# A change to a kernel

A Trainium2 kernel in raw Bass. Each change is traced through the code before it is run; then its result is given, and at the end why.

## The inputs

From the reference program:

~~~python
kernel_name = 'mk_gnn_preln_d4_gnn_r16_a962d7'
~~~

The reference program's inputs, by name, type and shape:

~~~text
x: float32 [6250, 128]
src: int32 [100000]
dst: int32 [100000]
edge_attr_3: float32 [100000, 3]
L0_gnn_W1: float32 [128, 128]
L0_gnn_b1: float32 [128]
L0_gnn_W2: float32 [128, 128]
L0_gnn_b2: float32 [128]
L2_gnn_W: float32 [128, 128]
L2_gnn_b: float32 [128]
L3_gnn_W1: float32 [131, 128]
L3_gnn_b1: float32 [128]
L3_gnn_W2: float32 [128, 128]
L3_gnn_b2: float32 [128]
L3_gnn_gamma: float32 [128]
L3_gnn_beta: float32 [128]
~~~

## The kernel

This version passes the check below. Parts that the changes do not touch are left out, as marked.

~~~python
import math
import concourse.bass as bass
from concourse import mybir
from contextlib import ExitStack
P = 128
N_NODES = 6250
N_EDGES = 100000
D_EDGE = 3
TILES = 4
CHUNK = TILES * P
CHUNKS = math.ceil(N_EDGES / CHUNK)
DST_ROW = CHUNK // 2
# ... lines 13 to 15 left out
NB = math.ceil(BLOCKS / GROUP) * GROUP
GROUPS = NB // GROUP
STEPS = CHUNKS + BLOCKS - 1
RING = 7
LAG = 3
PIECES = 4
PIECE = NB // PIECES
# ... lines 23 to 25 left out
LONG = 12
HOTS = 4
LOADED = 8
CAPS = 8
CAP_DIM = P // CAPS
# ... lines 31 to 37 left out
CONV1, CONV2, CAPS1, CAPS2, CAPS3, MEAN, EDGE = range(7)
PASSES = range(7)
GATHERS = (CONV1, CONV2, CAPS1, MEAN, EDGE)
SLOTS = {CONV1: FAR, CONV2: FAR, CAPS1: RING, CAPS2: RING, CAPS3: RING, MEAN: FAR, EDGE: FAR}
def uses_before(p, j, kind):
    return sum(CHUNKS // SLOTS[g] for g in kind if g < p and j < SLOTS[g])
def tiles_before(p, j):
    ends = sum((CHUNKS - 1) % SLOTS[g] == j for g in GATHERS if g < p)
    return uses_before(p, j, GATHERS) * TILES - ends * (TILES - LAST_TILES)
def build(nc, x_in, src_in, dst_in, dst_rows_in, row_last_in, last_row_in, last_col_in, attr_rows, w1, b1, w2, b2, w_mean, b_mean,
# ... lines 48 to 54 left out
    with ctx:
# ... lines 56 to 59 left out
        def sem(name):
            return ctx.enter_context(nc.semaphore(name))
        x = sb("x", [P, NB, P])
        h = sb("h", [P, NB, P])
        acc = sb("acc", [P, NB, P])
        u_parts = sb("u_parts", [P, NB, 3, P], bf16)
# ... lines 66 to 100 left out
        before = sb("before", [P, 2, 256])
# ... lines 102 to 139 left out
        share_p = [beside[:, 3 * P + i * TILES * CAPS:3 * P + (i + 1) * TILES * CAPS] for i in range(2)]
        caps_p = ps_c[:, 0:GROUP * CAPS]
# ... lines 142 to 149 left out
        tables = {p: nc.dram_tensor(f"table{p}", [NB * P, P], fp32, kind="Internal").ap() for p in GATHERS}
# ... lines 151 to 224 left out
        h_in = [sem(f"h_in{q}") for q in range(PIECES)]
# ... lines 226 to 230 left out
        root_out = sem("root_out")
        moments_ready = sem("moments_ready")
        blocks_normed = sem("blocks_normed")
        squared = sem("squared")
        caps_summed = sem("caps_summed")
# ... lines 236 to 241 stand in the diff
        x_flat, h_flat, acc_flat = (buf[:, :, :].rearrange("p b f -> p (b f)") for buf in (x, h, acc))
        sums_in = {CONV1: acc_flat, CONV2: h_flat, CAPS1: x_flat, CAPS2: x_flat, CAPS3: x_flat,
                   MEAN: acc_flat, EDGE: acc_flat}
        parts_flat = u_parts[:, :, :, :].rearrange("p b k f -> p (b k f)")
        WE_attr_flat = WE_attr[:, :, :].rearrange("k t f -> k (t f)")
        ENGINE = mybir.EngineType
# ... lines 248 to 262 left out
        class Step:
            def __init__(self, s0, k, at):
                self.s0, self.k, self.at = s0, k, at
                self.fixed = isinstance(s0, int)
# ... lines 267 to 270 left out
            def in_rounds(self, each, c):
                c += self.k // UNROLL * each
                if self.fixed:
# ... lines 274 to 289 left out
        def over_steps(eng, engine, body, lag, unroll=UNROLL, fixed=1, reach=None, ends=0, tables=True,
                       before=None, behind=None, tail=True):
            reach = lag if reach is None else reach
            window = UNROLL * max(1, math.ceil(reach / UNROLL))
            def values(s0, n):
                return chunks_of(engine, s0, n) if tables else None
            def one_tail(one, k, chunks, reach=window):
                s = steps_from(eng, STEPS, k + 1)[k]
                one(s, STEPS + k, lambda d, k=k: chunks[reach + k - d], lambda d, k=k: d > k)
            def rounds(s0, k0, n, back):
                left = max([one[1] for one in (before, behind) if one is not None], default=0)
                old = isinstance(s0, int) and s0 < left
                past = UNROLL * math.ceil(left / UNROLL)
                old_chunks = values(STEPS - past, past) if old else None
                chunks = values(s0 - back if back else s0, back + n)
                for k, s in enumerate(steps_from(eng, s0, n)):
                    if old and before is not None and s + 0 < before[1]:
                        one_tail(before[0], s + 0, old_chunks, past)
                    body(s, k0 + k, lambda d, k=k: chunks[back + k - d], lambda d, s=s: not s.fixed or s + 0 >= d)
                    if old and behind is not None and s + 0 < behind[1]:
                        one_tail(behind[0], s + 0, old_chunks, past)
            heads = next(n for n in range(max(fixed, window // UNROLL, math.ceil(lag / UNROLL)), STEPS)
                         if (STEPS - (n + ends) * UNROLL) % unroll == 0)
            for head in range(heads):
                rounds(head * UNROLL, head * UNROLL, UNROLL, min(head * UNROLL, window))
            with eng.Fori(0, (STEPS - (heads + ends) * UNROLL) // unroll) as g:
                rounds(g * unroll + heads * UNROLL, heads * UNROLL, unroll, window)
            for end in range(ends):
                s0 = STEPS - (ends - end) * UNROLL
                rounds(s0, s0, UNROLL, window)
            if lag and tail:
                chunks = values(STEPS - window, window)
                for k in range(lag):
                    one_tail(body, k, chunks)
        def on(k, age):
            return (k - age) % UNROLL == 0
        def blocks_at(eng, s, age, chunk):
            at = s.back(age)
            first = block_of(at, chunk(age))
            return ds(first if at.fixed else eng.snap(first), GROUP)
        def starts(s, age):
            return s.fixed and s + 0 == age
        assert GROUPS % 2 == 1 and UNROLL % HOTS == 0
        messages_at = [msg[:, i, :] for i in range(3)] + [before[:, :, :].rearrange("p g n -> p (g n)")]
        caps_cols = [ps_c[:, q * PIECE * CAPS:(q + 1) * PIECE * CAPS] for q in range(PIECES)]
        assert PIECES * PIECE * CAPS <= 512 and PIECES == 4
# ... lines 336 to 342 stand in the diff
                for n, a in ((1, CAPS1), (2, CAPS2), (3, CAPS3)):
                    for q in range(PIECES):
# ... lines 345 to 361 stand in the diff
                messages_at[buf].rearrange("p (c d) -> p c d", d=CAP_DIM),
                ring_flat[:, ds(ring_at(chunk), TILES * P)].rearrange("p (c d) -> p c d", d=CAP_DIM),
                shares.unsqueeze(2).to_broadcast([P, TILES * CAPS, CAP_DIM]), ALU.mult)
        hot_pairs = [hots[:, i, :, :] for i in range(HOTS)] + \
            [w[:, i, :, :].rearrange("p t f -> p (t f)").bitcast(bf16).rearrange("p (i n) -> p i n", i=2)
# ... lines 367 to 372 left out
        LOOP_FROM = PIECE_HEAD * UNROLL
        def hots_there(s, n):
            at = s + 0 if s.fixed else LOOP_FROM + s.k
            used = (n - 1) * (STEPS // LOADED + (at % LOADED >= STEPS % LOADED))
            count = 16 * (at // LOADED + 1 + used)
            return count if s.fixed else s.at((LOADED, count - 16 * LOOP_FROM // LOADED))
# ... lines 379 to 381 left out
        def piece(buf, q):
            return buf[:, q * PIECE:(q + 1) * PIECE]
        def group_block(buf, g, t):
            return buf[:, ds(g * GROUP, GROUP), :][:, t, :]
# ... lines 386 to 389 left out
        def near(b):
            half, at = divmod(b, NB // 2)
            place = acc[:, :, :].rearrange("p b f -> p (b f)") if half == 0 else \
                tmp.rearrange("p b f -> p (b f)")
            return place[:, at * DST_ROW:(at + 1) * DST_ROW].bitcast(i32)
        SPLIT_ORDER = sorted(((i, q) for i in range(3) for q in range(PIECES)),
                             key=lambda iq: (2 * iq[0] + iq[1], -iq[0]))
        PART_ORDER = [iq for iq in SPLIT_ORDER if iq[0] < 2]
# ... lines 398 to 407 left out
        def _(sp):
# ... lines 409 to 422 left out
            def load_attr(half, which):
                sp.dma_start(attr[:, half * RING * P:(half + 1) * RING * P],
                             attr_rows[ds(which, 1), :, :].rearrange("h k n -> (h k) n"))\
                  .then_inc(attr_in[half], 16)
            for half in range(FAR // RING):
                load_attr(half, half)
            sp.wait_ge(tabs_ready, 1)
            for p in PASSES:
                loads = p in (CAPS2, CAPS3)
                if p in (CONV1, MEAN):
                    source = acc if p == CONV1 else h
                    for i, (g0, g1) in enumerate(CUTS):
# ... lines 435 to 437 left out
                        elif g1 <= NORM_GROUPS:
# ... lines 439 to 443 left out
                if p == CAPS1:
                    sp.wait_ge(rows_stored, 16 * WINDOWS * 2)
                    for q in range(PIECES):
                        b0, b1 = q * PIECE, min((q + 1) * PIECE, BLOCKS)
# ... lines 448 to 467 left out
                def keys_of(c0, n):
                    return nc.values_load_multi_w_load_instructions(
                        key_row[0:1, ds(c0, n)], engines=[ENGINE.SP], min_val=0,
                        max_val=STEPS - 1, skip_runtime_bounds_check_because=BY_TABLE)[1]
                def far_round(q, first, last=False, p=p):
                    c0 = q * FAR
                    for half in range(2):
                        frees = not first or half
                        if frees:
                            keys = keys_of(c0 + (half - 1) * RING, RING)
                        if p == EDGE:
                            sp.wait_ge(attr_in[half], q * 16 + 16)
                            sp.sem_inc(attr_there, RING)
                        for j in range(RING):
                            publish(half * RING + j, q, last)
                            if frees:
                                free(keys[j], None, None)
                        if p == EDGE and frees and not (last and half):
                            load_attr(1 - half, q * 2 + (1 + half))
                def round_of(q, first, last=False, p=p, loads=loads):
# ... lines 488 to 490 left out
                    for j in range(RING):
# ... lines 492 to 494 left out
                        if loads:
# ... lines 496 to 499 left out
                            elif p == CAPS3 or j >= RING - LAG:
# ... lines 501 to 528 left out
            for g0, g1 in CUTS:
                sp.wait_ge(out_ready, g1)
                sp.dma_start(out.rearrange("p (b f) -> p b f", f=P)[:, g0 * GROUP:g1 * GROUP, :],
                             acc[:, g0 * GROUP:g1 * GROUP, :]).then_inc(stored, 16)
            sp.wait_ge(stored, 16 * len(CUTS))
        @block.gpsimd
        def _(pool):
# ... lines 536 to 559 left out
                      .then_inc(near_in[q], 16)
            pool.wait_ge(src_loaded, 16)
            def messages(m, past=None):
                G = STEPS * (CAPS1 + m)
                def body(s, k, chunk, have):
                    if have(0):
# ... lines 566 to 577 stand in the diff
                    nc.gpsimd.tensor_tensor(to, sums_out[k % len(sums_out)], to, ALU.add)\
                      .then_inc(step_added, 1)
                def make(s, k, chunk):
                    if k % 2 == 0:
                        at = k % HOTS
                        pool.wait_ge(exp_inverted, s + (G + 2))
                        pool.wait_ge(msg_ready, s + (G - 2))
                        nc.gpsimd.tensor_tensor(
                            prob_n[:, at:at + 2, :].rearrange("p i (t c) -> p (i t) c", c=CAPS),
                            prob[:, at:at + 2, :].rearrange("p i (t c) -> p (i t) c", c=CAPS),
                            psums[:, at:at + 2, :].rearrange("p i t -> p (i t)").unsqueeze(2)
                            .to_broadcast([P, 2 * TILES, CAPS]), ALU.mult).then_inc(share_ready, 2)
                    if m == 1 and s.fixed and s + 0 < 2:
                        pool.wait_ge(step_summed, s + (G - 1))
                    else:
# ... lines 593 to 599 stand in the diff
                slots = SLOTS[p]
                if before_this:
                    pool.wait_ge(slot_free, before_this)
                if p in (CONV1, MEAN):
                    pool.wait_ge(table_stored, 16 * len(CUTS) * (1 if p == CONV1 else 2))
# ... lines 605 to 616 left out
            for g in range(GROUPS):
                pool.wait_ge(out_scaled, g + 1)
                at = slice(g * GROUP, (g + 1) * GROUP)
                nc.gpsimd.tensor_tensor(acc[:, at, :], acc[:, at, :], h[:, at, :], ALU.add).then_inc(out_ready, 1)
        @block.tensor
        def _(pe):
# ... lines 623 to 670 left out
            def sum_step(s, k, p, rows, sums=ps_sum, read=step_added, hots_of=None):
                pe.wait_ge(hot_ready, s + (1 + STEPS * p))
                if not (s.fixed and s + STEPS * p < len(sums)):
                    pe.wait_ge(read, s + (STEPS * p + 1 - len(sums)))
                for t in range(TILES):
                    last = nc.tensor.matmul(sums[k % len(sums)][:, 0:P], lhsT=(onehot[:, k % HOTS, :, :] if hots_of is None else hots_of)[:, t, :],
                                            rhs=rows(t), start=(t == 0), stop=(t == TILES - 1))
                last.then_inc(step_summed, 1)
            def plain_pass(p, m, weights):
                product_age = 6 if p == MEAN else 5
                def body(s, k, chunk, have):
# ... lines 682 to 693 left out
                over_steps(pe, ENGINE.PE, body, 9 if p == MEAN else product_age, reach=0)
            def caps_pass(n, p, past=None):
                G = STEPS * p
                lag = SUM_LAG[p]
                back = 1 if p == CAPS1 else 0
# ... lines 699 to 706 stand in the diff
                                last = nc.tensor.transpose(ps_t[k % 2][:, t * P:(t + 1) * P],
                                                           hots[:, k % HOTS, 0, t * P:(t + 1) * P],
                                                           ident16[:, :])
                            last.then_inc(turned, 1)
                        else:
# ... lines 712 to 726 left out
                    if have(lag):
                        if p == CAPS2 and s.fixed and s + 0 < lag + 2:
# ... lines 729 to 735 left out
                over_steps(pe, ENGINE.PE, body, lag, LOADED, PIECE_HEAD if n else 1,
                           before=past if p == CAPS2 else None, behind=past if p == CAPS3 else None,
                           tail=p == CAPS3)
                return body, lag
            def edge_pass():
                G = STEPS * EDGE
                def body(s, k, chunk, have):
# ... lines 743 to 755 left out
                over_steps(pe, ENGINE.PE, body, 8, reach=2)
# ... lines 757 to 761 left out
            pe.wait_ge(part_out, len(PART_ORDER))
            pe.wait_ge(rest_out, len(PART_ORDER))
            past = caps_pass(0, CAPS1)
            past = caps_pass(1, CAPS2, past)
            caps_pass(2, CAPS3, past)
# ... lines 767 to 769 left out
        def _(act):
            roots = [0]
            def root(buf):
                roots[0] += 1
                act.wait_ge(root_in, roots[0])
                nc.scalar.activation(buf, buf, ACT.Sqrt).then_inc(root_out, 1)
            def copy_turned(s, m, age):
# ... lines 777 to 780 left out
                nc.scalar.activation(win_t.rearrange("p t f -> p (t f)"), ps_a[:, :], ACT.Copy)\
                  .then_inc(win_copied, UNROLL)
            def copy_rows(s, age):
# ... lines 784 to 787 left out
                nc.scalar.activation(row_t.rearrange("p t f -> p (t f)"), ps_c[:, :], ACT.Copy)\
# ... lines 789 to 805 left out
            def plain_pass(p, m):
                def rows_of(q, win):
                    return tables[q].rearrange("(b p) f -> p b f", p=P)[:, win, :]
                def body(s, k, chunk, have):
# ... lines 810 to 816 left out
                    if p != CONV1 and on(k, 9) and have(9):
# ... lines 818 to 823 left out
                        norm_window(s, m - 1, 9, (acc if p == CONV2 else h)[:, win, :], win, ACT.Relu)
                        if p == CONV2:
                            act.wait_ge(win_normed, s.back(9) + UNROLL)
                            nc.scalar.activation(win_sq.rearrange("p t f -> p (t f)"),
                                                 win_h.rearrange("p t f -> p (t f)"), ACT.Square)\
# ... lines 829 to 844 left out
                over_steps(act, ENGINE.Activation, body, {CONV1: 9, CONV2: 11, MEAN: 11}[p])
# ... lines 846 to 857 left out
                for t in range(GROUP):
                    last = nc.scalar.activation(group_block(to, g, t), group_block(source, g, t), func,
                                                bias=group_block(shift_cols, g, t),
                                                scale=group_block(rstd_cols, g, t))
                last.then_inc(blocks_normed, 1)
# ... lines 863 to 894 stand in the diff
                            if n:
                                act.wait_ge(caps_normed, PIECES * (n - 1) + q + 1)
                            else:
                                act.wait_ge(h_in[q], 16)
                        else:
                            act.wait_ge(rest_out, len(PART_ORDER) * n + PART_ORDER.index((i - 1, q)) + 1)
                        if i < 2:
                            nc.scalar.activation(piece(u_parts, q)[:, :, i, :],
                                                 piece(buf if i == 0 else x, q), ACT.Copy)\
                              .then_inc(part_out, 1)
                        else:
                            nc.scalar.activation(piece(x, q), piece(h, q), ACT.Copy)\
                              .then_inc(acc_started, 1)
# ... lines 908 to 926 left out
            def first_caps(s, k, chunk, have):
                G = STEPS * CAPS1
                if have(0):
                    if not (s.fixed and s + 0 < HOTS):
                        act.wait_ge(hots_saved[k % HOTS], s.in_rounds(16, 0))
                    act.wait_ge(hot_ready, s + (G + 1))
                    nc.scalar.activation(hots[:, k % HOTS, 0, :],
                                         first_hots[k % LOADED].rearrange("p t f -> p (t f)"),
                                         ACT.Copy).then_inc(hot16_ready, 1)
                if have(2):
                    save(s.back(2), k - 2)
                if have(1):
                    act.wait_ge(turned, s + G)
                    nc.scalar.activation(hots[:, (k - 1) % HOTS, 1, :], ps_t[(k - 1) % 2][:, :], ACT.Copy)\
# ... lines 941 to 945 left out
                if s.fixed and s + 0 < STEPS:
                    piece_work(s, CAPS1)
            def later_caps(n, p):
                G = STEPS * p
                def body(s, k, chunk, have):
                    if p == CAPS2 and s.fixed and s + 0 == 2:
# ... lines 952 to 956 left out
                    if have(1):
                        act.wait_ge(logit_ready, s + G)
                        if p == CAPS2 and s.fixed and s + 0 <= 2:
# ... lines 960 to 966 left out
                        nc.scalar.activation(onehot[:, (k - 1) % HOTS, :, :].rearrange("p t f -> p (t f)"),
                                             hot_pairs[hot_pair(n, k - 1)][:, 0, :], ACT.Copy)\
                          .then_inc(hot_ready, 1)
                        if not (s.fixed and s + (LOADED - 1) >= STEPS):
                            act.wait_ge(hot_ready, s + G)
                            load(s.back(1 - LOADED), n, k + LOADED - 1)
                        elif p == CAPS2:
# ... lines 974 to 976 left out
                    if have(4):
                        act.wait_ge(step_summed, s + (G - 3))
                        act.wait_ge(step_added, s + (G - 7))
                        nc.scalar.activation(sums_out[k % len(sums_out)], four_sums[k % len(four_sums)][:, 0:P],
                                             ACT.Copy).then_inc(sum_out, 1)
                    if s.fixed and s + 0 < STEPS:
                        piece_work(s, p)
                return body
            over_steps(act, ENGINE.Activation, first_caps, 2, LOADED, ends=8, tables=False, tail=False)
# ... lines 986 to 989 left out
            over_steps(act, ENGINE.Activation, second_caps, 4, LOADED, PIECE_HEAD, ends=8, tables=False,
                       before=(first_caps, 2), tail=False)
            over_steps(act, ENGINE.Activation, third_caps, 4, LOADED, PIECE_HEAD, ends=8, tables=False,
                       behind=(second_caps, 4))
            caps_root(3, 2)
            for i, (b0, b1) in enumerate(MOMENT_PARTS):
                if i == 2:
                    caps_root(3, 3)
                    norm_groups(x, h, ACT.Relu, 6, NORM_GROUPS)
                root(small[:, 2, b0:b1])
                norms[0] += 1
# ... lines 1001 to 1008 stand in the diff
            norm_groups(h, x, ACT.Relu, 0, GROUPS)
            act.sem_inc(attr_t_ready, STEPS * EDGE)
            act.sem_inc(msg_ready, STEPS)
            G = STEPS * EDGE
            def body(s, k, chunk, have):
                if have(0):
# ... lines 1015 to 1017 left out
                    nc.scalar.activation(attr_t[0:TILES * D_EDGE, k % 2, :],
                                         attr[:, ds((chunk(0) % FAR) * P, P)], ACT.Copy)\
# ... lines 1020 to 1031 left out
            over_steps(act, ENGINE.Activation, body, 11)
            norm_rows(x, acc, groups=0)
            for g in SCALAR_NORMS:
                act.wait_ge(y_in[g // 4], 16)
                norm_group(x, acc, ACT.Identity, g)
        @block.vector
        def _(dve):
            links = [0]
            V = nc.vector
            def link(ins):
                links[0] += 1
                ins.then_inc(chain, 1)
                dve.wait_ge(chain, links[0])
            def each_group(body, first=0):
                with dve.Fori(first, GROUPS) as g:
                    for t in range(GROUP):
                        last = body(g, t)
# ... lines 1049 to 1059 left out
            def moments(buf, g, t):
                return V.bn_stats(group_block(stats, g, t), group_block(buf, g, t))
            norms = [0]
            def layernorm(b0, b1):
                mean_e, var_e, mean_o, var_o = (stats[:, b0:b1, i] for i in (1, 2, 4, 5))
                total, diff, var, rstd, shift = (small[:, i, b0:b1] for i in range(5))
                V.tensor_tensor(total, mean_e, mean_o, ALU.add)
                link(V.tensor_tensor(diff, mean_e, mean_o, ALU.subtract))
                V.tensor_tensor(var, var_e, var_o, ALU.add)
                link(V.tensor_tensor(rstd, diff, diff, ALU.mult))
                link(V.scalar_tensor_tensor(out=diff, in0=rstd, scalar=P / 4.0, in1=var, op0=ALU.mult,
                                            op1=ALU.add))
                V.tensor_scalar(var, diff, 1.0 / P, LN_EPS, ALU.mult, ALU.add).then_inc(root_in, 1)
                root()
                link(V.reciprocal(rstd, var))
# ... lines 1075 to 1087 left out
            def biased(s, m, age, bias):
                product = product_of(s, m, age)
                V.tensor_tensor(product, product, per_feature(bias, GROUP), ALU.add)\
# ... lines 1091 to 1093 left out
            def window_moments(s, m, n, age, rows):
# ... lines 1095 to 1104 left out
                V.tensor_tensor(diff, mean_e, mean_o, ALU.subtract)
                V.tensor_tensor(total, mean_e, mean_o, ALU.add)
                V.tensor_tensor(var, var_e, var_o, ALU.add).then_inc(win_spread, UNROLL)
# ... lines 1108 to 1110 left out
                V.scalar_tensor_tensor(out=diff, in0=square, scalar=P / 4.0, in1=var, op0=ALU.mult,
                                       op1=ALU.add).then_inc(win_mixed, UNROLL)
                dve.wait_ge(win_mixed, done)
                V.tensor_scalar(var, diff, 1.0 / P, LN_EPS, ALU.mult, ALU.add).then_inc(win_var, UNROLL)
# ... lines 1115 to 1122 left out
            def rows(buf, win):
                return per_row(buf[:, win], [P, GROUP, P])
            def hot(s, k, chunk, p):
                row0 = s + 0
                buffers = first_hots if p == CAPS1 else first_hots[0:HOTS]
                if p == CAPS1 and s.fixed and s + 0 < LOADED:
# ... lines 1129 to 1131 left out
                V.scalar_tensor_tensor(out=buffers[k % len(buffers)],
# ... lines 1133 to 1135 left out
                                       op0=ALU.add, op1=ALU.is_equal).then_inc(hot_ready, 1)
# ... lines 1137 to 1147 left out
            def plain_pass(p, window, lag):
                ahead = len(plain_sums) - 1
                def body(s, k, chunk, have):
# ... lines 1151 to 1160 left out
            link(V.tensor_copy(row_last, row_last_i))
            for q in range(GROUPS):
                for b in range(q * GROUP, (q + 1) * GROUP):
                    at = b % PIECE * DST_ROWS
                    last = V.tensor_scalar(less_rows[:, at:at + DST_ROWS], row_last, node_id[:, b:b + 1],
                                           0.0, ALU.is_lt, ALU.add, accum_out=found[:, b:b + 1])
                link(last)
# ... lines 1168 to 1172 left out
            link(V.tensor_scalar(tmp_col[:, :], last_col[:, :], 7, None, ALU.logical_shift_right))
            V.tensor_scalar(low_row[:, :], tmp_row[:, :], float(BLOCKS - 1), None, ALU.min)
            link(V.tensor_scalar(low_col[:, :], tmp_col[:, :], float(BLOCKS - 1), None, ALU.min))
            V.tensor_tensor(key_row[:, :], low_row[:, :], iota[0:1, 0:CHUNKS], ALU.add)
            link(V.tensor_tensor(key_col[:, :], low_col[:, :], iota_c[:, :], ALU.add))
# ... lines 1178 to 1182 left out
            V.scalar_tensor_tensor(out=minus_block[:, :], in0=iota[:, :], scalar=-1.0, in1=ps_a[:, 0:256],
                                   op0=ALU.mult, op1=ALU.add)
            link(V.tensor_scalar(small[:, 6, 0:1], iota[:, 0:1], 1.0, None, ALU.mult))
# ... lines 1186 to 1190 left out
            def nearest(q):
                dve.wait_ge(near_in[q], 16 * GROUP)
                for b in range(q * GROUP, (q + 1) * GROUP):
                    at = b % PIECE * DST_ROW
                    last = V.tensor_scalar(less[:, at:at + DST_ROW], near(b), node_id[:, b:b + 1], 0.0,
                                           ALU.is_lt, ALU.add, accum_out=below[:, b:b + 1])
                link(last)
            def degrees(i, known):
                b0, b1 = DEG_PARTS[i]
                cols = slice(b0 + i, known)
                V.scalar_tensor_tensor(out=first_edge[:, cols], in0=found[:, cols], scalar=float(DST_ROW),
                                       in1=below[:, cols], op0=ALU.mult, op1=ALU.add).then_inc(first_ready, 1)
                part = slice(b0, b1)
                dve.wait_ge(next_first, i + 1)
                link(V.tensor_tensor(deg[:, part], ps_b[:, part], first_edge[:, part], ALU.subtract))
                link(V.tensor_scalar(deg[:, part], deg[:, part], 0.0, None, ALU.max))
                V.tensor_scalar(small[:, 5, part], deg[:, part], 1.0, None, ALU.add).then_inc(root_in, 1)
                V.tensor_scalar(no_edge[:, part], deg[:, part], 0.0, None, ALU.is_equal)
                link(V.tensor_scalar(small[:, 6, part], deg[:, part], 1.0, None, ALU.max))
                V.reciprocal(rdeg[:, part], small[:, 6, part])
            def scaled_rows(i):
                part = slice(*DEG_PARTS[i])
                root()
                link(V.reciprocal(dinv[:, part], small[:, 5, part]))
                for g0, g1 in CUTS[2 * i:2 * i + 2]:
                    cut = slice(g0 * GROUP, g1 * GROUP)
                    dve.wait_ge(blocks_normed, g1)
                    V.tensor_tensor(acc[:, cut, :], h[:, cut, :],
# ... lines 1219 to 1230 left out
            def conv1_window(s, k, chunk, have):
                if on(k, 6) and have(6):
                    win = blocks_at(dve, s, 6, chunk)
                    read_window(s, 0, CONV1, 6,
                                lambda into: V.tensor_tensor(into, acc[:, win, :], rows(dinv_p, win), ALU.mult))
# ... lines 1236 to 1245 left out
            link(V.tensor_copy(iota_p, iota[:, 0:P]))
# ... lines 1247 to 1249 left out
            def conv2_window(s, k, chunk, have):
# ... lines 1251 to 1254 left out
                if on(k, 9) and have(9):
                    win = blocks_at(dve, s, 9, chunk)
                    product = biased(s, 1, 9, B2)
                    V.tensor_tensor(acc[:, win, :], x[:, win, :], product, ALU.add).then_inc(win_out, UNROLL)
                    window_moments(s, 1, 0, 9, acc[:, win, :])
                if on(k, 10) and have(10):
                    window_scales(s, 0, 10, blocks_at(dve, s, 10, chunk))
                if on(k, 11) and have(11):
                    dve.wait_ge(win_squares, s.back(11) + UNROLL)
                    V.tensor_reduce(caps_p,
                                    win_sq.rearrange("p t (c d) -> p (t c) d", d=CAP_DIM), AX, ALU.add)\
                     .then_inc(win_caps_sum, UNROLL)
                if on(k, 12) and have(12):
                    done = s.back(12) + UNROLL
                    cols = caps_p
                    caps = win_h.rearrange("p t (c d) -> p (t c) d", d=CAP_DIM)
                    dve.wait_ge(win_caps_root, done)
                    V.tensor_scalar(cols, cols, 1e-12, None, ALU.max).then_inc(win_caps_max, UNROLL)
                    dve.wait_ge(win_caps_max, done)
                    V.reciprocal(cols, cols).then_inc(win_caps_inv, UNROLL)
                    dve.wait_ge(win_caps_inv, done)
                    V.tensor_tensor(caps, caps, per_row(cols, [P, GROUP * CAPS, CAP_DIM]), ALU.mult)\
# ... lines 1277 to 1283 stand in the diff
                dve.wait_ge(caps_rooted, PIECES * (n - 1) + q + 1)
# ... lines 1285 to 1326 stand in the diff
                    if i == 0:
                        to, rest = piece(x, q), piece(source, q)
                    else:
                        dve.wait_ge(rest_out, len(PART_ORDER) * n + PART_ORDER.index((0, q)) + 1)
                        to, rest = piece(u_parts, q)[:, :, 2, :], piece(x, q)
                    V.tensor_tensor(to, rest, piece(u_parts, q)[:, :, i, :], ALU.subtract)\
                     .then_inc(rest_out, 1)
            def caps_pass(n, p, past=None):
# ... lines 1335 to 1338 left out
                def body(s, k, chunk, have):
                    one, two = (k - near) % 2, (k - far) % 2
                    def sum_exps():
                        dve.wait_ge(prob_ready, s + (G + 1 - far))
                        V.tensor_reduce(psums[:, two, :],
                                        prob[:, two, :].rearrange("p (t c) -> p t c", c=CAPS), AX, ALU.add)\
# ... lines 1345 to 1348 left out
                    def share():
                        dve.wait_ge(exp_inverted, s + (G + 1 - far))
                        V.tensor_tensor(share_p[two].rearrange("p (t c) -> p t c", c=CAPS),
                                        prob[:, two, :].rearrange("p (t c) -> p t c", c=CAPS),
                                        per_row(psums[:, two, :], [P, TILES, CAPS]), ALU.mult)\
                         .then_inc(share_ready, 1)
                    def sum_pair():
                        at = (k - 3) % HOTS
                        dve.wait_ge(prob_ready, s + (G - 1))
                        if p == CAPS2 and s.fixed and s + 0 == 3:
# ... lines 1359 to 1361 left out
                        V.tensor_reduce(psums[:, at:at + 2, :],
                                        prob[:, at:at + 2, :].rearrange("p i (t c) -> p i t c", c=CAPS),
                                        AX, ALU.add).then_inc(exp_summed, 2)
# ... lines 1365 to 1373 left out
                    if have(near):
                        place = ring_at(chunk(near))
                        if not s.fixed:
# ... lines 1377 to 1386 left out
                    if have(near):
# ... lines 1388 to 1390 left out
                        V.tensor_reduce(logit[:, one, :],
                                        zu[:, one, :].rearrange("p (c d) -> p c d", d=CAP_DIM), AX, ALU.add)\
# ... lines 1393 to 1402 left out
                    if s.fixed and s + 0 < STEPS:
                        piece_work(s, p)
                over_steps(dve, ENGINE.DVE, body, lag, LOADED if p == CAPS1 else LONG, PIECE_HEAD - 1 if n else 1,
                           ends=PIECE_TAIL, before=past, tail=p == CAPS3)
                return body, lag
            for done in (zu_ready, logit_ready, msg_ready, share_ready, exp_summed, exp_inverted):
                dve.sem_inc(done, STEPS * CAPS1)
            make_parts(0, h)
            dve.wait_ge(acc_started, PIECES)
# ... lines 1412 to 1428 stand in the diff
            for b in range(NORM_GROUPS * GROUP, NB):
                last = V.tensor_scalar(h[:, b, :], x[:, b, :], small[:, 3, b:b + 1], small[:, 4, b:b + 1],
                                       ALU.mult, ALU.add)
            link(last)
            own = h[:, NORM_GROUPS * GROUP:, :]
# ... lines 1434 to 1436 left out
            link(V.tensor_tensor(acc[:, :, :], h[:, :, :], per_row(no_edge_p, [P, NB, P]), ALU.mult))
            dve.wait_ge(table_stored, 32 * len(CUTS))
            def mean_window(s, k, chunk, have):
                if on(k, 6) and have(6):
                    win = blocks_at(dve, s, 6, chunk)
                    read_window(s, 2, MEAN, 6,
                                lambda into: V.tensor_tensor(into, acc[:, win, :], rows(rdeg_p, win), ALU.mult))
                if on(k, 9) and have(9):
# ... lines 1445 to 1447 left out
                    V.scalar_tensor_tensor(out=h[:, win, :], in0=product, scalar=0.0, in1=x[:, win, :],
                                           op0=ALU.max, op1=ALU.add).then_inc(win_out, UNROLL)
# ... lines 1450 to 1452 left out
                if on(k, 12) and have(12):
# ... lines 1454 to 1456 left out
                    V.tensor_tensor(win_rows, ps_b[:, :].rearrange("p (t f) -> p t f", f=P),
                                    per_feature(BE, GROUP), ALU.add).then_inc(win_rows_ready, UNROLL)
            plain_pass(MEAN, mean_window, 12)
            V.memset(acc[:, :, :], 0.0).then_inc(acc_started, 1)
# ... lines 1461 to 1463 left out
            link(V.tensor_copy(bt_p, BT[:, :]))
            for b in range(NB):
                last = V.scalar_tensor_tensor(out=x[:, b, :], in0=bo_p, scalar=deg[:, b:b + 1],
                                              in1=x[:, b, :], op0=ALU.mult, op1=ALU.add)
            link(last)
            link(V.tensor_tensor(h[:, :, :], h[:, :, :], bt_p.unsqueeze(1).to_broadcast([P, NB, P]),
                                 ALU.add))
            dve.sem_inc(pre_ready, STEPS * EDGE)
            G = STEPS * EDGE
            def edge_body(s, k, chunk, have):
# ... lines 1474 to 1476 left out
                if have(1):
# ... lines 1478 to 1481 left out
                    V.tensor_tensor(zu[:, one, :], ps_u[one][:, :],
                                    ring_of(EDGE)[:, ds(ring_at(chunk(1), EDGE), TILES * P)], ALU.add)\
# ... lines 1484 to 1486 left out
                if on(k, 6) and have(6):
                    win = blocks_at(dve, s, 6, chunk)
                    read_window(s, 3, EDGE, 6,
                                lambda into: V.tensor_tensor(
                                    into, acc[:, win, :], one_p.unsqueeze(2).to_broadcast([P, GROUP, P]),
                                    ALU.mult))
                if on(k, 10) and have(10):
                    win = blocks_at(dve, s, 10, chunk)
                    dve.wait_ge(rows_stored, s.back(10).in_rounds(16, 16 * WINDOWS * 3))
                    V.tensor_tensor(win_y, x[:, win, :], product_of(s, 3, 10), ALU.add)\
# ... lines 1497 to 1503 left out
            over_steps(dve, ENGINE.DVE, edge_body, 10)
# ... lines 1505 to 1508 left out
            for g in range(GROUPS):
                if g in VECTOR_NORMS:
                    dve.wait_ge(y_in[g // 4], 16)
                    for t in range(GROUP):
                        b = g * GROUP + t
                        last = V.tensor_scalar(acc[:, b, :], x[:, b, :], small[:, 3, b:b + 1],
                                               small[:, 4, b:b + 1], ALU.mult, ALU.add)
                    link(last)
                else:
                    dve.wait_ge(blocks_normed, NORMED[3] + SCALAR_NORMS.index(g) + 1)
                at = slice(g * GROUP, (g + 1) * GROUP)
                V.tensor_tensor(acc[:, at, :], acc[:, at, :],
# ... lines 1521 to 1561 left out
~~~

## The check

Each version is built for the chip and then run in the instruction-level simulator with its race detector on. The run must end, and the outputs must be finite and agree with the reference within bounds. A version can fail by a data race, a semaphore race, a deadlock, NaN or inf, wrong values, a read of memory that it has not written, or a refusal by the build. The simulator fills memory that was never written with NaN and refuses most reads of bytes that still belong to an earlier tile.

## Change 1, to the kernel above

~~~diff
--- before.py
+++ after.py
@@ -236,6 +236,7 @@
         caps_rooted = sem("caps_rooted")
         caps_normed = sem("caps_normed")
         rest_out = sem("rest_out")
+        last_rest_out = sem("last_rest_out")
         part_out = sem("part_out")
         acc_started = sem("acc_started")
         ring_flat = ring[:, :, :].rearrange("p j n -> p (j n)")
@@ -336,7 +337,9 @@
         MOMENT_PARTS = [(0, 2 * PIECE), (2 * PIECE, 3 * PIECE), (3 * PIECE, NB)]
         def whole_at(q):
             return min(CHUNKS - 1 + (q + 1) * PIECE, STEPS)
-        HALVES = (slice(0, (PIECE + 1) // 2), slice((PIECE + 1) // 2, PIECE))
+        THIRDS = [slice((PIECE * i + 2) // 3, (PIECE * (i + 1) + 2) // 3) for i in range(3)]
+        SECOND_RESTS = {1: (12, 16, 17), 2: (11, 13, 15), 3: ()}
+        SUMS_AT = {1: (13, 17, 18), 2: (15, 17, 19), 3: ()}
         PIECE_HEAD, PIECE_TAIL = 11, 9
         def piece_at(s, p, d):
             if s.fixed:
@@ -345,17 +348,19 @@
                         if (p - a) * STEPS + (s + 0) == CHUNKS + 7 + (q + 1) * PIECE + d:
                             return n, q
             return None
-        def half(buf, q, i):
-            return piece(buf, q)[:, HALVES[i]]
+        def third(buf, q, i):
+            return piece(buf, q)[:, THIRDS[i]]
         def scratch(q, i):
             at = q * PIECE * (3 * P // 2)
-            h0 = HALVES[i].start * P
+            h0 = THIRDS[i].start * P
             return u_parts[:, :, :, :].rearrange("p b k f -> p (b k f)").bitcast(fp32)[
-                :, at + h0:at + HALVES[i].stop * P].rearrange("p (b f) -> p b f", f=P)
+                :, at + h0:at + THIRDS[i].stop * P].rearrange("p (b f) -> p b f", f=P)
         def cols_of(q, i):
-            return caps_cols[q][:, HALVES[i].start * CAPS:HALVES[i].stop * CAPS]
-        def halves_before(n, q):
-            return 2 * (PIECES * (n - 1) + q)
+            return caps_cols[q][:, THIRDS[i].start * CAPS:THIRDS[i].stop * CAPS]
+        def thirds_before(n, q):
+            return 3 * (PIECES * (n - 1) + q)
+        def rests_before(n, q):
+            return 2 * thirds_before(n, q) if n == 1 else 2 * thirds_before(n, 0) + 3 * q
         sums_out = [m[:, 0:P] for m in (next_row, next_block)] + [iota[:, 0:P], iota[:, P:2 * P]]
         def message(eng, buf, chunk, shares):
             return eng.tensor_tensor(
@@ -566,12 +571,21 @@
                         make(s, k, chunk)
                     if have(3):
                         add(s.back(3), k - 3, chunk(3))
+                    for i in range(3):
+                        at = piece_at(s, CAPS1 + m, SECOND_RESTS[2][i])
+                        if s.fixed and s + 0 < STEPS and at is not None and at[0] == 2:
+                            rest_of_second(*at, i)
+                def rest_of_second(n, q, i):
+                    pool.wait_ge(part_out, len(PART_ORDER) + 2 * thirds_before(n, q) + 3 + i + 1)
+                    nc.gpsimd.tensor_tensor(third(u_parts, q, i)[:, :, 2, :], third(x, q, i),
+                                            third(u_parts, q, i)[:, :, 1, :], ALU.subtract)\
+                      .then_inc(last_rest_out, 1)
                 def add(s, k, chunk):
                     place = block_of(s, chunk) * P
                     if not s.fixed:
                         place = pool.snap(place)
                     if s.fixed and (s + 0) % PIECE == 0 and s + 0 < PIECES * PIECE:
-                        pool.wait_ge(acc_started, PIECES + halves_before(m, (s + 0) // PIECE + 1))
+                        pool.wait_ge(acc_started, PIECES + thirds_before(m, (s + 0) // PIECE + 1))
                     pool.wait_ge(step_added, s + G)
                     pool.wait_ge(sum_out, s + (G + 1))
                     to = x_flat[:, ds(place, P)]
@@ -593,7 +607,8 @@
                         pool.wait_ge(step_summed, s + (G + 1 - len(messages_at)))
                     pool.wait_ge(share_ready, s + (G + 1))
                     message(nc.gpsimd, k % len(messages_at), chunk(0), prob_n[:, k % HOTS, :]).then_inc(msg_ready, 1)
-                over_steps(pool, ENGINE.Pool, body, 3, LONG, PIECE_HEAD, behind=past, tail=m == 2)
+                over_steps(pool, ENGINE.Pool, body, 3, LONG, PIECE_HEAD, ends=5 if m == 1 else 0, behind=past,
+                           tail=m == 2)
                 return body, 3
             for n, p in enumerate(GATHERS):
                 before_this = CHUNKS * p
@@ -699,8 +714,10 @@
                 def body(s, k, chunk, have):
                     if have(0):
                         if n and s.fixed and (s + 0) % PIECE == 0 and s + 0 < PIECES * PIECE:
-                            pe.wait_ge(part_out, len(PART_ORDER) + 2 * halves_before(n, (s + 0) // PIECE + 1))
-                            pe.wait_ge(rest_out, len(PART_ORDER) + 2 * halves_before(n, (s + 0) // PIECE + 1))
+                            pe.wait_ge(part_out, len(PART_ORDER) + 2 * thirds_before(n, (s + 0) // PIECE + 1))
+                            pe.wait_ge(rest_out, len(PART_ORDER) + rests_before(n, (s + 0) // PIECE + 1))
+                            if n == 2:
+                                pe.wait_ge(last_rest_out, 3 * ((s + 0) // PIECE + 1))
                         if p == CAPS1:
                             pe.wait_ge(hot16_ready, s + (G + 1))
                             for t in range(TILES):
@@ -863,32 +880,39 @@
             rstd_cols, shift_cols = (small[:, i, :].unsqueeze(2) for i in (3, 4))
             def squares(n, q, i):
                 act.wait_ge(step_added, STEPS * (CAPS1 + n - 1) + whole_at(q))
-                nc.scalar.activation(scratch(q, i), half(x, q, i), ACT.Square).then_inc(squared, 1)
+                nc.scalar.activation(scratch(q, i), third(x, q, i), ACT.Square).then_inc(squared, 1)
             def caps_root(n, q):
-                act.wait_ge(caps_summed, halves_before(n, q) + 2)
+                act.wait_ge(caps_summed, thirds_before(n, q) + 3)
                 nc.scalar.activation(caps_cols[q], caps_cols[q], ACT.Sqrt).then_inc(caps_rooted, 1)
             def first_part(n, q, i):
-                act.wait_ge(caps_normed, halves_before(n, q) + i + 1)
-                nc.scalar.activation(half(u_parts, q, i)[:, :, 0, :], half(x, q, i), ACT.Copy).then_inc(part_out, 1)
+                act.wait_ge(caps_normed, thirds_before(n, q) + i + 1)
+                nc.scalar.activation(third(u_parts, q, i)[:, :, 0, :], third(x, q, i), ACT.Copy).then_inc(part_out, 1)
             def second_part(n, q, i):
-                act.wait_ge(rest_out, len(PART_ORDER) + 2 * halves_before(n, q) + i + 1)
-                nc.scalar.activation(half(u_parts, q, i)[:, :, 1, :], half(x, q, i), ACT.Copy).then_inc(part_out, 1)
+                act.wait_ge(rest_out, len(PART_ORDER) + rests_before(n, q) + i + 1)
+                nc.scalar.activation(third(u_parts, q, i)[:, :, 1, :], third(x, q, i), ACT.Copy).then_inc(part_out, 1)
             def start_sums(n, q, i):
-                act.wait_ge(rest_out, len(PART_ORDER) + 2 * halves_before(n, q) + 2 + i + 1)
-                nc.scalar.activation(half(x, q, i), half(h, q, i), ACT.Copy).then_inc(acc_started, 1)
+                if n == 1:
+                    act.wait_ge(rest_out, len(PART_ORDER) + rests_before(n, q) + 3 + i + 1)
+                else:
+                    act.wait_ge(last_rest_out, 3 * q + i + 1)
+                nc.scalar.activation(third(x, q, i), third(h, q, i), ACT.Copy).then_inc(acc_started, 1)
             def piece_work(s, p):
-                for i in range(2):
+                for i in range(3):
                     at = piece_at(s, p, i - 4)
                     if at is not None:
                         squares(*at, i)
-                    if piece_at(s, p, 6 + i) is not None and piece_at(s, p, 6 + i)[0] < 3:
-                        first_part(*piece_at(s, p, 6 + i), i)
-                    if piece_at(s, p, 9 + i) is not None and piece_at(s, p, 9 + i)[0] < 3:
-                        second_part(*piece_at(s, p, 9 + i), i)
-                    if piece_at(s, p, 12 + i) is not None and piece_at(s, p, 12 + i)[0] < 3:
-                        start_sums(*piece_at(s, p, 12 + i), i)
-                if piece_at(s, p, 2) is not None:
-                    caps_root(*piece_at(s, p, 2))
+                    at = piece_at(s, p, 7 + i)
+                    if at is not None and at[0] < 3:
+                        first_part(*at, i)
+                    at = piece_at(s, p, 10 + i)
+                    if at is not None and at[0] < 3:
+                        second_part(*at, i)
+                    for n in (1, 2):
+                        at = piece_at(s, p, SUMS_AT[n][i])
+                        if at is not None and at[0] == n:
+                            start_sums(*at, i)
+                if piece_at(s, p, 3) is not None:
+                    caps_root(*piece_at(s, p, 3))
             def split(n, buf):
                     for i, q in SPLIT_ORDER:
                         if i == 0:
@@ -1001,8 +1025,8 @@
                 act.wait_ge(moments_ready, norms[0])
                 if i == 0:
                     norm_groups(x, h, ACT.Relu, 0, 4)
-                    squares(3, 3, 0)
-                    squares(3, 3, 1)
+                    for third_of in range(3):
+                        squares(3, 3, third_of)
                 elif i == 1:
                     norm_groups(x, h, ACT.Relu, 4, 6)
             plain_pass(MEAN, 2)
@@ -1277,7 +1301,7 @@
                      .then_inc(win_rows_ready, UNROLL)
             plain_pass(CONV2, conv2_window, 12)
             def sum_squares(n, q, i):
-                dve.wait_ge(squared, halves_before(n, q) + i + 1)
+                dve.wait_ge(squared, thirds_before(n, q) + i + 1)
                 V.tensor_reduce(cols_of(q, i), scratch(q, i).rearrange("p b (c d) -> p (b c) d", d=CAP_DIM),
                                 AX, ALU.add).then_inc(caps_summed, 1)
             def invert_norms(n, q):
@@ -1285,42 +1309,43 @@
                 link(V.tensor_scalar(caps_cols[q], caps_cols[q], 1e-12, None, ALU.max))
                 link(V.reciprocal(caps_cols[q], caps_cols[q]))
             def divide(n, q, i):
-                caps = half(x, q, i).rearrange("p b (c d) -> p (b c) d", d=CAP_DIM)
+                caps = third(x, q, i).rearrange("p b (c d) -> p (b c) d", d=CAP_DIM)
                 V.tensor_tensor(caps, caps, per_row(cols_of(q, i), list(caps.shape)), ALU.mult)\
                  .then_inc(caps_normed, 1)
             def rest_of_first(n, q, i):
-                dve.wait_ge(part_out, len(PART_ORDER) + 2 * halves_before(n, q) + i + 1)
-                V.tensor_tensor(half(x, q, i), half(x, q, i), half(u_parts, q, i)[:, :, 0, :], ALU.subtract)\
+                dve.wait_ge(part_out, len(PART_ORDER) + 2 * thirds_before(n, q) + i + 1)
+                V.tensor_tensor(third(x, q, i), third(x, q, i), third(u_parts, q, i)[:, :, 0, :], ALU.subtract)\
                  .then_inc(rest_out, 1)
             def rest_of_second(n, q, i):
-                dve.wait_ge(part_out, len(PART_ORDER) + 2 * halves_before(n, q) + 2 + i + 1)
-                V.tensor_tensor(half(u_parts, q, i)[:, :, 2, :], half(x, q, i), half(u_parts, q, i)[:, :, 1, :],
+                dve.wait_ge(part_out, len(PART_ORDER) + 2 * thirds_before(n, q) + 3 + i + 1)
+                V.tensor_tensor(third(u_parts, q, i)[:, :, 2, :], third(x, q, i), third(u_parts, q, i)[:, :, 1, :],
                                 ALU.subtract).then_inc(rest_out, 1)
             def residual(n, q, i):
-                dve.wait_ge(caps_normed, halves_before(n, q) + i + 1)
-                link(V.tensor_tensor(half(x, q, i), half(x, q, i), half(acc, q, i), ALU.add))
+                dve.wait_ge(caps_normed, thirds_before(n, q) + i + 1)
+                link(V.tensor_tensor(third(x, q, i), third(x, q, i), third(acc, q, i), ALU.add))
             def piece_moments(q, i):
-                for b in range(q * PIECE + HALVES[i].start, q * PIECE + HALVES[i].stop):
+                for b in range(q * PIECE + THIRDS[i].start, q * PIECE + THIRDS[i].stop):
                     last = V.bn_stats(stats[:, b, :], x[:, b, :])
                 link(last)
             def piece_work(s, p):
-                for i in range(2):
+                if piece_at(s, p, 5) is not None:
+                    invert_norms(*piece_at(s, p, 5))
+                for i in range(3):
                     if piece_at(s, p, i) is not None:
                         sum_squares(*piece_at(s, p, i), i)
-                    if piece_at(s, p, 5 + i) is not None:
-                        divide(*piece_at(s, p, 5 + i), i)
-                    at = piece_at(s, p, 8 + i)
+                    if piece_at(s, p, 6 + i) is not None:
+                        divide(*piece_at(s, p, 6 + i), i)
+                    at = piece_at(s, p, 9 + i)
                     if at is not None and at[0] < 3:
                         rest_of_first(*at, i)
                     elif at is not None:
                         residual(*at, i)
-                    at = piece_at(s, p, 11 + i)
-                    if at is not None and at[0] < 3:
+                    at = piece_at(s, p, SECOND_RESTS[1][i])
+                    if at is not None and at[0] == 1:
                         rest_of_second(*at, i)
-                    elif at is not None:
+                    at = piece_at(s, p, 12 + i)
+                    if at is not None and at[0] == 3:
                         piece_moments(at[1], i)
-                if piece_at(s, p, 4) is not None:
-                    invert_norms(*piece_at(s, p, 4))
             def make_parts(n, source):
                 for i, q in PART_ORDER:
                     dve.wait_ge(part_out, len(PART_ORDER) * n + PART_ORDER.index((i, q)) + 1)
@@ -1412,17 +1437,18 @@
             past = caps_pass(0, CAPS1)
             past = caps_pass(1, CAPS2, past)
             caps_pass(2, CAPS3, past)
+            sum_squares(3, 2, 2)
             layernorm(*MOMENT_PARTS[0])
             for q in range(2, PIECES):
-                for i in range(2):
+                for i in range(3):
                     if q > 2:
                         sum_squares(3, q, i)
                 invert_norms(3, q)
-                for i in range(2):
+                for i in range(3):
                     divide(3, q, i)
-                for i in range(2):
+                for i in range(3):
                     residual(3, q, i)
-                for i in range(2):
+                for i in range(3):
                     piece_moments(q, i)
                 layernorm(*MOMENT_PARTS[q - 1])
             dve.wait_ge(moments_ready, norms[0])
~~~

### Trace

1. Hunks in order.
- Adds the semaphore `last_rest_out`.
- Replaces `HALVES` by `THIRDS`, and adds `SECOND_RESTS` and `SUMS_AT`. `third`, `scratch` and `cols_of` index x, u_parts and the ps_c columns. `thirds_before` and `rests_before` give the counts.
- Pool: gains `rest_of_second` for n=2 (reads x and u_parts k=1, writes u_parts k=2, increments `last_rest_out`), a new `acc_started` count, and `ends=5` for m=1.
- PE: new `part_out`, `rest_out` and `last_rest_out` waits.
- ACT: squares, root, parts and sum starts by thirds at new ages; the final squares become three.
- DVE: the same work by thirds, with invert at age 5 and placed first; epilogue loops of three plus `sum_squares(3, 2, 2)`.

2. Constants. There are 49 blocks. Four PIECES, an odd GROUPS and groups of four fit NB = 52 and PIECE = 13. CHUNKS = 196, STEPS = 244, and UNROLL is taken as 4. `THIRDS` evaluates to 0:5, 5:9, 9:13, which covers 13 blocks with no gap. Scratch slices in fp32 words are 0:640, 640:1152 and 1152:1664, inside a piece's 2496. Columns are 40+32+32 = 104 per piece, 416 in all, under 512.

3. Event times. `piece_at` matches at 216+d, 229+d, 242+d and 255+d for q = 0..3. At or above 244 it falls in the next pass, so q=3 sits at 11+d. Are all events in fixed steps?
- DVE: ends=9 gives fixed steps from 208 and heads=10 gives 0..39. Its latest head event is d=17 at 28.
- ACT: ends=8 gives 212 onward, and the first square is at 216-4 = 212. Its head reaches 43, and its latest start is d=19 at 30.
- Pool m=1: 56-n must divide by 3, so heads=11 and the loop runs 15 trips to 224. The first rest is at 227, then 229, 231, 240, 242. The rest at 244 becomes step 0 of m=2, followed by 9, 11, 13, 22, 24, 26. For m=2 heads=13, so all are fixed.
No event is lost.

4. Does Pool's new loop phase disturb rotating buffers? The loop's k0 is 44 and the ends start at k=224. Both are 0 modulo 4, and `messages_at`, HOTS and `sums_out` have four entries. The last add gate, s=39, runs in step 42, still inside 44 fixed steps. The phase is kept.

5. Counts on `rest_out`, n=1. Rests of first come at 9, 10, 11 and of second at 12, 16, 17. The next piece starts at 22, so increments stay in order. `second_part` waits 8+6q+i+1 and `start_sums` waits 8+6q+3+i+1, each the right increment. For n=2, `rests_before` is 24+3q; n=1 made exactly 24 and only the first rests go there. PE's 8+24+3(q+1) agrees.

6. Counts on `part_out`. Each piece gives three first parts (7, 8, 9) and three second parts (10, 11, 12). Pool waits 8+2·thirds+3+i+1, the i-th second part. For n=2, q=0, i=0 that is 8+24+4 = 36, made by ACT step 226, and Pool takes it at 227. `last_rest_out` rises in the order (q, i), from Pool alone, so 3q+i+1 names one increment.

7. Could Pool's new operation race? It reads `third(x, q, i)`, last written by DVE's `rest_of_first`. The path is DVE `rest_out` → ACT `second_part` → `part_out` → Pool. It writes u_parts k=2 over bytes that held scratch. DVE reaches `divide` only after `caps_rooted`, which needs all three `caps_summed`, so every scratch read has ended. ACT overwrites x only after `act.wait_ge(last_rest_out, 3 * q + i + 1)`. PE reads k=2 only behind `pe.wait_ge(last_rest_out, 3 * ((s + 0) // PIECE + 1))`. The operands are SBUF, elementwise fp32 and bf16, with no PSUM, which meets the Trainium skill's rule that GpSimd cannot touch PSUM. Each Q7 core stays on its own partitions.

8. Do Pool and ACT block each other? Pool's even step 226 wants `exp_inverted` for 226 and 227, made by DVE near 229 from ACT near 228 or 229. Pool 227 then finishes, and ACT waits for it at 231. Likewise Pool 229 serves ACT 233 and Pool 231 serves ACT 235. ACT's own `step_added` wait at T concerns the add of T-8, done in Pool step T-5. No cycle appears. DVE to ACT margins stay one step (2→3, 6→7, 9→10, 16→17) and ACT to DVE at least two.

9. Are sums started before the adds? For n=1, q=1 ends at 229+18 = 247, step 3 of CAPS2, before Pool's step 16; q=2 ends at 16 against 29 and q=3 at 29 against 42. For n=2 the ends are 4, 17 and 30, against 16, 29 and 42. For CAPS1 safety comes from `dve.wait_ge(acc_started, PIECES)` before DVE's pass.

10. ps_c, shared by ACT and DVE. ACT's Sqrt on piece q follows the third `caps_summed`. DVE next touches the bank in `invert_norms`, behind `caps_rooted`. Ages 3 and 4 of one piece meet ages 16 and 17 of the former one, which are x and u_parts work. The two engines alternate, as the Trainium skill's PSUM collision rule requires.

11. Final pass, n=3. q=0 and q=1 moments end at 230 and 243. q=2 sums fall at 242, 243 and 244; the third is outside the pass, and `sum_squares(3, 2, 2)` before the first layernorm supplies it. ACT squared it at 240. ACT's `caps_root(3, 2)` waits 3·10+3 = 33, and the increments number 30+3. q=3 squares come after the first root, with 36 expected and made. DVE's layernorm waits for ACT's root, which follows `caps_root(3, 2)`, already fed. No cycle.

12. Do totals leak onward? `acc_started` now ends at 4+24 = 28 instead of 20, and `V.memset(acc[:, :, :], 0.0).then_inc(acc_started, 1)` adds one later. Any wait on `acc_started` for that memset would stand in left-out lines. If it is a fixed 21, it would pass early and be a race. The printed lines do not show it. No other changed total has a printed later wait that disagrees.

13. Weighing. The printed code holds together in counts, ages and orders. The riskiest new access is Pool's k=2 write, closed by its `part_out` wait and by PE's and ACT's `last_rest_out` waits. The remaining doubt is a possible unseen consumer of `acc_started` after the memset. The forecast is a pass.

Verdict before the run: it passes the check (chance of passing: 75 in 100).

### Result

The version passed the check. It also gave the right result on a Trainium2 chip.

## Why change 1 passed

A near version deadlocked:

~~~text
DeadlockException: Deadlock detected!
simulate(): machine quiescent with 16 timeline(s) still parked — deadlock:
  core 0 I-14852: parked on SemWait { wait: SyncWait { sync_type: semaphore, id: 128, ant_name: Some("table_stored"), wait_mode: sem_ge_imm, wait_value: Some(128), wait_reg: None }, receive_overhead_ns: 8 }
  core 0 I-1840: parked on SemWait { wait: SyncWait { sync_type: semaphore, id: 232, ant_name: Some("blocks_normed"), wait_mode: sem_ge_imm, wait_value: Some(17), wait_reg: None }, receive_overhead_ns: 0 }
[cut]
~~~

From that version to this one:

~~~diff
--- before.py
+++ after.py
@@ -1438,8 +1438,9 @@
             past = caps_pass(1, CAPS2, past)
             caps_pass(2, CAPS3, past)
+            sum_squares(3, 2, 2)
             layernorm(*MOMENT_PARTS[0])
             for q in range(2, PIECES):
                 for i in range(3):
-                    if q > 2 or i > 1:
+                    if q > 2:
                         sum_squares(3, q, i)
                 invert_norms(3, q)
~~~

The easiest place to break is the epilogue after the last capsule pass. For n=3, q=2 the DVE sums fall at steps 242, 243 and 244. STEPS is 244, so the third lies outside the pass.

ACT first runs `caps_root(3, 2)`, which waits for `caps_summed` at 3·10+3 = 33, and only then `root(small[:, 2, b0:b1])` for the first part. The passes give 24+6+2 = 32. DVE issues `sum_squares(3, 2, 2)` before `layernorm(*MOMENT_PARTS[0])`, so the 33rd increment comes before DVE stops in `root()`. Its own input, the square of step 240, is already behind ACT.

In the near version that sum stood after the layernorm, under `if q > 2 or i > 1:`. DVE then waits for a root that ACT reaches only after the 33rd sum, and DVE makes that sum only after the root. This ring comes from the code; the cut message does not print it. The printed waits are likely downstream: `blocks_normed` at 17 fits SP waiting for the four groups of `norm_groups(x, h, ACT.Relu, 0, 4)` after 13 earlier ones, and `table_stored` at 128 fits Pool's wait for the MEAN table. The deciding rule is from the code: each engine's stream meets its waits in order, and this order has no ring.

The trace in hindsight. The forecast was right. Step 11 decided it: it found the third q=2 sum outside the pass, counted 33 and saw `caps_root(3, 2)` "already fed" before the layernorm's root. That is the place the near version broke. Step 2 rested on a guess for left-out lines (UNROLL "taken as 4"). Step 12 left open whether a wait for the memset on `acc_started` stands in left-out lines. The simulator pass shows that no stale count harms this version there, and the chip gave the right result. Step 13 named Pool's k=2 write as the riskiest access; the near version shows that the epilogue order was at least as fragile.

To carry over. When piece work is split finer, find the parts that slip past the last step of the final pass, and check that each is issued before the first wait, on the same engine, for something the other engine does only after receiving that part.
